# A change to a kernel

A Trainium2 kernel in raw Bass. Each change is traced through the code before it is run; then its result is given, and at the end why.

## The inputs

From the reference program:

~~~python
kernel_name = 'mk_gnn_ffn_d2_gnn_r8_2027c5'
~~~

The reference program's inputs, by name, type and shape:

~~~text
x: float32 [1250, 512]
src: int32 [41250]
dst: int32 [41250]
L0_gnn_wc: float32 [512, 512]
L0_gnn_wn: float32 [512, 512]
L0_gnn_bias: float32 [512]
L0_ffn_ln_g: float32 [512]
L0_ffn_ln_b: float32 [512]
L0_ffn_Wq: float32 [512, 512]
L0_ffn_Wk: float32 [512, 512]
L0_ffn_Wv: float32 [512, 512]
L0_ffn_Wo: float32 [512, 512]
L0_ffn_qn_g: float32 [64]
L0_ffn_kn_g: float32 [64]
L0_ffn_gate_W: float32 [512, 8]
L0_ffn_gate_b: float32 [8]
L0_ffn_W1: float32 [8, 512, 256]
L0_ffn_b1: float32 [8, 256]
L0_ffn_W2: float32 [8, 256, 512]
L0_ffn_b2: float32 [8, 512]
L1_gnn_W_self: float32 [512, 512]
L1_gnn_W_neigh: float32 [512, 512]
L1_gnn_bias: float32 [512]
L1_gnn_gamma: float32 [512]
L1_gnn_beta: float32 [512]
L1_ffn_pos_w: float32 [512, 1, 3]
L1_ffn_pos_b: float32 [512]
L1_ffn_qkv_w: float32 [1536, 512]
L1_ffn_qkv_b: float32 [1536]
L1_ffn_wo_w: float32 [512, 512]
L1_ffn_wo_b: float32 [512]
~~~

## The kernel

This version passes the check below. Parts that the changes do not touch are left out, as marked.

~~~python
from contextlib import ExitStack
import concourse.bass as bass
from concourse import mybir
F32 = mybir.dt.float32
F16 = mybir.dt.float16
F32R = mybir.dt.float32r
I32 = mybir.dt.int32
ALU = mybir.AluOpType
ACT = mybir.ActivationFunctionType
AX_X = mybir.AxisListType.X
P = 128
N = 1250
NT = (N + P - 1) // P
NP = NT * P
TAIL = N - (NT - 1) * P
D = 512
KD = D // P
H = 8
DH = D // H
HP = H // 2
NE = 41250
ET = (NE + P - 1) // P
EG = (ET + P - 1) // P
# ... lines 24 to 43 left out
BANK = 512
# ... lines 45 to 63 left out
def graph_in(nc, m, io, space, wc, own, hi, lo, ahead):
# ... lines 65 to 84 left out
    for t in range(ET):
        for kind, at in (("cols", cols_at), ("own", own_at)):
            if t in at:
                side[kind, at[t]] = len(order)
                order.append((kind, at[t]))
# ... lines 90 to 93 left out
    with ExitStack() as ctx:
        s = Stage(nc, m, ctx, "gi")
        (s_made, s_zeroed, s_blank, s_edges, s_nodes, s_small, s_wc, s_base, s_split, s_flag, s_keyed, s_cols,
         s_lined, s_flagged, s_onehot, s_used, s_closed, s_drained, s_flipped, s_kept, s_shift, s_mean, s_var, s_inv,
# ... lines 98 to 101 left out
        raw = space("raw", 69632, [P, 2, EG, P], I32)
        part = space("part", 72704, [P, 2, EG, P], I32)
        key = space("key", 75776, [P, 4, EG, P])
        ends = space("ends", 81920, [P, 3, EG * P])
# ... lines 106 to 108 left out
        tile_i = space("tile_i", 96992, [P, EG], I32)
        base = space("base", 97024, [P, EG])
        worst = space("worst", 97056, [P, 3])
# ... lines 112 to 117 left out
        ps_f = s.psum("ps_f", [P, 3 * BANK])
        ps_s = s.psum("ps_s", [P, 2, BANK])
        ps_w = ps_s[0:1, 0, :]
# ... lines 121 to 125 left out
        def _(sp):
            sp.wait_ge(s_blank, 2)
            for n, name in enumerate(("src", "dst")):
                e = io[name]
                for g in range(EG):
                    rows = min(P, full - g * P)
                    sp.dma_start(raw[0:rows, n, g, :], e[g * P * P:(g * P + rows) * P].rearrange(
# ... lines 133 to 138 stand in the diff
                sp.dma_start(vec[:, :], io[small].rearrange("(a d) -> a d", a=1).broadcast_to([P, D])
                             ).then_inc(s_small, 16)
            sp.dma_start(m.v_b[:, :], io["L1_ffn_qkv_b"][2 * D:3 * D].rearrange("(a d) -> a d", a=1)
                         .broadcast_to([P, D])).then_inc(s_small, 16)
            for dst, src in ahead[1]:
# ... lines 144 to 147 left out
        def _(pool):
            pool.iota(tile_i[:, :], [[P, EG]], base=0, channel_multiplier=1).then_inc(s_made, 1)
            pool.memset(m.identf[:, :], 0.0).then_inc(s_made, 1)
            pool.wait_ge(s_made, 2)
            pool.affine_select(out=m.identf[:, :], in_=m.identf[:, :], compare_op=ALU.not_equal, fill=1.0,
# ... lines 153 to 166 left out
            pool.tensor_tensor(m.shift[:, :], st[:, 1, :], m.scale[:, :], ALU.mult).then_inc(s_scaled, 1)
# ... lines 168 to 171 left out
        def _(dve):
            dve.memset(raw[:, 0, :, :], AWAY).then_inc(s_blank, 1)
            dve.memset(raw[:, 1, :, :], N - 1).then_inc(s_blank, 1)
            dve.memset(m.X[:, NT - 1, :], 0.0).then_inc(s_zeroed, 1)
            dve.memset(none[:, :], 0.0).then_inc(s_blank, 1)
            dve.wait_ge(s_made, 1)
            dve.tensor_scalar(tile_i[:, :], tile_i[:, :], SLOPE, None, ALU.mult).then_inc(s_base, 1)
# ... lines 179 to 181 left out
            dve.tensor_scalar(base[:, :], tile_i[:, :], float(-REACH), 0.0, ALU.add, ALU.max).then_inc(s_base, 1)
            dve.wait_ge(s_base, 3)
            dve.tensor_scalar(base[:, :], base[:, :], float(N - WIN), None, ALU.min).then_inc(s_base, 1)
            dve.wait_ge(s_made, 4)
            dve.tensor_copy(m.ruler[:, :], ruler_i[:, :]).then_inc(s_base, 1)
            dve.tensor_copy(m.ident16[:, :], m.identf[:, :]).then_inc(s_base, 1)
            dve.wait_ge(s_edges, 16 * 2 * (EG + 1))
            dve.tensor_scalar(part[:, 0, :, :], raw[:, 0, :, :], P - 1, None, ALU.bitwise_and).then_inc(s_split, 1)
            dve.tensor_scalar(part[:, 1, :, :], raw[:, 0, :, :], 7, None, ALU.arith_shift_right).then_inc(s_split, 1)
# ... lines 191 to 208 stand in the diff
            dve.tensor_scalar(flag[:, 1:2], flag[:, 0:1], -1e6, None, ALU.is_gt).then_inc(s_flag, 1)
# ... lines 210 to 216 stand in the diff
            def one_hot(u, b_of, m_of, width):
                dve.tensor_scalar(hot_b[:, u, :], m.ruler[:, 0:P], b_of, None, ALU.is_equal)
                dve.tensor_scalar(hot_m[:, u, 0:width], m.ruler[:, 0:width], m_of, None, ALU.is_equal
                                  ).then_inc(s_onehot, 1)
            def invert():
                dve.wait_ge(s_var, NT + 1)
# ... lines 223 to 228 stand in the diff
                    with dve.Fori(chunks[0], chunks[-1] + 1) as c:
                        with dve.Fori(0, ET) as t:
                            dve.wait_ge(s_used, c * ET + t + 1)
                            one_hot(0, ends[:, 0, bass.ds(t, 1)], ends[:, 2, bass.ds(t, 1)], CW)
                        dve.wait_ge(s_used, c * ET + ET + 1)
                        dve.tensor_scalar(ends[:, 2, :], ends[:, 2, :], float(-CW), None, ALU.add
                                          ).then_inc(s_shift, 1)
                        dve.wait_ge(s_shift, c + 1)
            with dve.Else():
                for t in range(ET):
# ... lines 239 to 242 left out
                    one_hot(t % HOTS, ends[:, 0, t:t + 1], ends[:, 1, t:t + 1], WIN * NT)
        @block.tensor
        def _(pe):
            def flip(j):
                if j:
                    pe.wait_ge(s_kept, j)
                for a in range(NT):
                    mm = pe.matmul(ps_f[:, a * P:(a + 1) * P], m.AT[:, a, j * P:(j + 1) * P], m.ident16[:, :],
                                   start=True, stop=True)
                mm.then_inc(s_flipped, 1)
            def open_side(kind, n):
                v = side[kind, n]
# ... lines 255 to 257 left out
            def turn_rows(t):
                bank = open_side("cols", t)
                pe.wait_ge(s_rows, t + 1)
                for k in range(KD):
                    mm = pe.transpose(bank[:, k * P:(k + 1) * P], xn[:, t % XR, k * P:(k + 1) * P], m.identf[:, :])
# ... lines 263 to 270 left out
                mm.then_inc(s_side, 1)
            def beside(t):
                if t in cols_at:
                    turn_rows(cols_at[t])
# ... lines 275 to 288 stand in the diff
            pe.wait_ge(s_flagged, 1)
# ... lines 290 to 295 stand in the diff
                        pe.wait_ge(s_drained, c - CHUNKS + 1)
                    pe.matmul(bank[:, 0:CW], none[:, :], m.ruler[:, 0:CW], start=True, stop=False)
                    with pe.Fori(0, ET) as t:
                        pe.wait_ge(s_onehot, t + (c * ET + 1))
# ... lines 300 to 331 left out
                    for c0, j in flips_at.get(t, ()):
                        pe.wait_ge(s_drained, c0 + 1)
                        flip(j)
        @block.scalar
# ... lines 336 to 341 stand in the diff
            act.dma_start(m.X[0:TAIL, NT - 1, :], x[(NT - 1) * P:N, :]).then_inc(s_nodes, 16)
            def mean():
                act.wait_ge(s_nodes, 64)
                for t in range(NT):
                    act.activation(hi[:, t, :], m.X[:, t, :], ACT.Copy, accum_out=st[:, 0, t:t + 1]
# ... lines 347 to 349 left out
            def variance(ts):
                act.wait_ge(s_mean, NT + 1)
                for t in ts:
                    act.activation(hi[:, t, :], m.X[:, t, :], ACT.Square, bias=st[:, 1, t:t + 1],
# ... lines 354 to 359 left out
            def normed(t):
# ... lines 361 to 364 left out
                act.activation(xn[:, t % XR, :], m.X[:, t, :], ACT.Identity, bias=m.shift[:, t:t + 1],
                               scale=m.scale[:, t:t + 1]).then_inc(s_rows, 1)
                act.wait_ge(s_rows, t + 1)
                act.copy(hi[:, t, :], xn[:, t % XR, :]).then_inc(s_high, 1)
            def keep_cols(t):
# ... lines 370 to 373 left out
                act.copy(xt[:, t % XT, :, :], ps_s[:, v % 2, :].rearrange("p (k c) -> p k c", k=KD)
                         ).then_inc(s_side_kept, 1)
            def keep_own(t):
                v = side["own", t]
                act.wait_ge(s_side, v + 1)
                act.copy(own[:, t, :], ps_s[:, v % 2, :]).then_inc(s_side_kept, 1)
            def keep_flip(j):
                act.wait_ge(s_flipped, j + 1)
                act.activation(m.A[:, j, :], ps_f[:, 0:NP], ACT.Copy, accum_out=m.deg_d[:, j:j + 1]
                               ).then_inc(s_kept, 1)
            for t in range(ET):
                if t == 10:
                    mean()
                elif t == 22:
# ... lines 388 to 408 left out
def causal_layer(nc, m, io, space, wqkv, gains, QO, KT, V, ahead):
# ... lines 410 to 413 left out
    groups, before = [], [0]
# ... lines 415 to 426 left out
    with ExitStack() as ctx:
# ... lines 428 to 461 left out
        ps_o = banks[:, 7, 0:P]
# ... lines 463 to 467 left out
        def _(sp):
# ... lines 469 to 482 left out
            for half in range(2):
                sp.wait_ge(s_fetched[half], 64 * HP)
# ... lines 485 to 521 left out
        def _(pe):
            def turn_x(t):
                pe.wait_ge(s_rows, t + 1)
                if t:
                    pe.wait_ge(s_cols, t)
# ... lines 527 to 529 left out
            def project(t, n, done):
                pe.wait_ge(s_cols, t + 1)
# ... lines 532 to 565 left out
            def scores(n):
# ... lines 567 to 569 left out
                if h == 0:
                    pe.wait_ge(s_staged_k, 2)
# ... lines 572 to 592 left out
            def weigh(v):
# ... lines 594 to 599 left out
                last = before[pairs[v][1] + 1] - 1
                pe.wait_ge(s_kept_a, kept_upto["act"][last])
                if kept_upto["dve"][last]:
                    pe.wait_ge(s_kept_d, kept_upto["dve"][last])
# ... lines 604 to 620 left out
        def _(act):
# ... lines 622 to 640 left out
            def keep_v(t):
                act.wait_ge(s_v_ps, t + 1)
                act.copy(V[:, t, :], ps_v).then_inc(s_v_kept, 1)
# ... lines 644 to 669 left out
            def keep(n):
                for g, (a, w) in enumerate(groups[n]):
                    q = before[n] + g
                    if kept_by[q] == "act":
                        act.wait_ge(s_turned, q + 1)
                        w = -(-w // P) * P
                        act.copy(turned(n)[:, a:a + w], ps_t(q)[:, 0:w]).then_inc(s_kept_a, 1)
# ... lines 677 to 690 left out
        def _(dve):
            def scale_cols(t):
# ... lines 693 to 698 left out
                ins.then_inc(s_cols, 1)
# ... lines 700 to 716 left out
            dve.tensor_scalar(gains[:, 2 * KD + 1:2 * KD + 2], gains[:, 2 * KD + 1:2 * KD + 2], float(DH) ** 0.5,
                              None, ALU.mult).then_inc(s_gained, 1)
# ... lines 719 to 726 left out
            dve.tensor_copy(kh[:, 0, :], kl[:, 0, :].bitcast(F32)).then_inc(s_staged_k, 1)
            dve.wait_ge(s_staged_k, 1)
            dve.tensor_tensor(kl[:, 0, :], kl[:, 0, :].bitcast(F32), kh[:, 0, :].bitcast(F32), ALU.subtract
                              ).then_inc(s_staged_k, 1)
            def largest(n):
# ... lines 732 to 735 left out
                dve.tensor_tensor(own, own, m.causal[:, 0:w - t * P], ALU.add).then_inc(s_masked, 1)
# ... lines 737 to 770 left out
def experts(nc, m, io, space, QO, wo, gw, gb, b1, b2, s_early, early_done, w1, w2, AT, at_kept, ahead):
# ... lines 772 to 796 left out
    with ExitStack() as ctx:
# ... lines 798 to 907 left out
        def _(act):
            def keep(G, u, to):
                w = GROUPS[G][1]
                act.wait_ge(s_h_ps, u + 1)
                act.copy(to[:, 0:w], h_bank(u)[:, 0:w]).then_inc(s_h_free, 1)
# ... lines 913 to 945 left out
        def _(dve):
            def gates(G):
# ... lines 948 to 958 left out
                dve.tensor_reduce(total, gx[:, 1, 0:nr, :], AX_X, ALU.add).then_inc(s_step, 1)
# ... lines 960 to 962 left out
                dve.tensor_tensor(g[:, t0:t0 + nr, :], gx[:, 1, 0:nr, :], inv.unsqueeze(2).broadcast_to([P, nr, EX]),
                                  ALU.mult).then_inc(s_gate, 1)
# ... lines 965 to 970 left out
            def add(G, e):
                for t in tiles(G):
                    n = rows(t)
                    x_t = m.X[0:n, t, :]
                    v = x_use[e, t]
                    dve.wait_ge(s_x_ps, v + 1)
                    if e == "b2":
                        dve.tensor_tensor(x_t, x_t, x_bank(v)[0:n, :], ALU.add).then_inc(s_x_free, 1)
                    else:
                        dve.wait_ge(s_x_free, v - len(tiles(G)) + 1)
                        dve.scalar_tensor_tensor(out=x_t, in0=x_bank(v)[0:n, :], scalar=g[0:n, t, e:e + 1], in1=x_t,
                                                 op0=ALU.mult, op1=ALU.add).then_inc(s_x_free, 1)
            for G in range(NG):
# ... lines 984 to 986 left out
                add(G, "b2")
                for e in range(EX):
                    add(G, e)
# ... lines 990 to 992 left out
                for t in tiles(G):
                    dve.bn_stats(m.stats[:, t, :], m.X[:, t, :])
def top_layer(nc, m, io, space, raw_qk, raw_v, taps, qb, s_ahead, ahead_done, out):
# ... lines 996 to 1000 left out
    scale = float(D) ** -0.5
    v_groups = [range(0, 4), range(4, 8), range(8, NT)]
    turns = [0, KD, 2 * KD, 1, KD + 1, 2 * KD + 1, 2, KD + 2, 2 * KD + 2, 3, KD + 3, 2 * KD + 3]
    qk_jobs = [[("q", 0)], [("k", 0)], [("q", 1)], [("k", 1)], [("q", 2), ("k", 2)]]
    work_at, kept_after, jobs_before = {}, {}, {}
    for i in range(1, HP):
        for v, job in enumerate(qk_jobs):
# ... lines 1008 to 1015 stand in the diff
        if n in work_at:
            jobs += 1
# ... lines 1018 to 1032 stand in the diff
        QO = space("tl_QO", 0, [P, KD, NP])
        KT = space("tl_KT", 20480, [P, 2, NP])
# ... lines 1035 to 1041 stand in the diff
        qs = space("tl_qs", 86016, [P, 2, NP], F32R)
        kh = space("tl_kh", 96256, [P, 2, NP], F32R)
        kl = space("tl_kl", 106496, [P, 2, NP], F32R)
        qh = space("tl_qh", 116736, [P, NP], F32R)
        ex = space("tl_ex", 121856, [P, EXS, NP])
# ... lines 1047 to 1056 left out
        ps_t, ps_o = banks[:, 6, :], banks[:, 7, :]
# ... lines 1058 to 1062 left out
        def proj_bank(t):
            return banks[:, t % 6, :]
# ... lines 1065 to 1068 left out
        def _(sp):
            sp.wait_ge(s_first_kept, 6)
            for i in range(HP):
                for half in range(2):
                    r = slice(half * DH, (half + 1) * DH)
                    if i:
                        sp.wait_ge(s_job_kept, qk_kept[i])
                        sp.wait_ge(s_scored, (2 * i + half - 1) * NT)
                    for arrived, rows in ((kl, KT[r, i % 2:i % 2 + 1, :]), (qs, QO[r, i:i + 1, :])):
# ... lines 1078 to 1089 stand in the diff
                sp.dma_start(out[t * P:t * P + rows, :], m.X[0:rows, t, :]).then_inc(s_stored, 16)
            sp.wait_ge(s_stored, 16 * NT)
        @block.gpsimd
        def _(pool):
            upper, lower = slice(0, DH), slice(DH, P)
            def stage(hi, step):
# ... lines 1096 to 1102 left out
                elif step == 1:
                    op = pool.tensor_tensor(kl[:, half, :], kl[:, half, :].bitcast(F32),
                                            kh[:, half, :].bitcast(F32), ALU.subtract)
                elif step == 2:
                    op = pool.tensor_copy(qh[lower, :], qs[lower, half, :].bitcast(F32))
                elif step == 3:
# ... lines 1109 to 1114 left out
            def negate(n):
                pool.wait_ge(s_max, n + 1)
                pool.tensor_scalar(negm[:, n:n + 1], m8[:, n % TOPS, 0:1], -1.0, None, ALU.mult).then_inc(s_negm, 1)
# ... lines 1118 to 1124 left out
            def normalise(j):
# ... lines 1126 to 1129 left out
                pool.tensor_tensor(QO[r, i, t * P:(t + 2) * P], ot[r, j % 2, :], spread_to[r, j % 2, :], ALU.mult
                                   ).then_inc(s_normed, 1)
                pool.wait_ge(s_normed, j + 1)
# ... lines 1133 to 1137 left out
            for n in range(TN + 4):
                if n < TN:
                    negate(n)
                if 0 <= n - 1 < TN:
                    subtract(n - 1)
                if n >= 5 and n % 2:
                    normalise((n - 5) // 2)
# ... lines 1145 to 1150 stand in the diff
        @block.tensor
        def _(pe):
            def turn_weight(v):
                b = turns[v]
                raw = raw_v[:, b - 2 * KD, :] if b >= 2 * KD else raw_qk[:, b, :]
                if v >= 2:
                    pe.wait_ge(s_w_kept, v - 1)
                for k in range(KD):
                    mm = pe.transpose(banks[:, v % 2, k * P:(k + 1) * P], raw[:, k * P:(k + 1) * P], m.identf[:, :])
                mm.then_inc(s_w_turned, 1)
            def turn_rows(t):
# ... lines 1162 to 1164 left out
                for k in range(KD):
                    mm = pe.transpose(banks[:, 2 + t % 2, k * P:(k + 1) * P], zn[:, t % 3, k * P:(k + 1) * P],
                                      m.identf[:, :])
# ... lines 1168 to 1188 left out
            for job in qk_jobs:
                for name, c in job:
# ... lines 1191 to 1197 left out
            for v, ts in enumerate(v_groups):
                if v >= 2:
                    pe.wait_ge(s_job_kept, v - 1)
                project_v(banks[:, 7 - v % 2, :], 0, ts).then_inc(s_job, 1)
            def scores(n):
                i, half, t = place(n)
                if n == 0:
                    pe.wait_ge(s_staged_k, 2)
# ... lines 1206 to 1209 left out
                for part in (kh, kl):
                    for a, w in pieces(N):
                        mm = pe.matmul(logits(n)[:, a:a + w], qs[:, half, t * P:(t + 1) * P],
                                       part[:, half, a:a + w], start=(part is kh), stop=(part is kl))
                mm.then_inc(s_scored, 1)
            def spread(j):
# ... lines 1216 to 1218 left out
                for u in range(2):
                    mm = pe.matmul(ps_t[r, (2 + u) * P:(3 + u) * P],
                                   inv[:, 2 * j + u:2 * j + u + 1].broadcast_to([P, DH]), m.identf[:, :],
                                   start=True, stop=True)
                return mm
            def turn(n, g):
                if g == 0:
                    pe.wait_ge(s_probs, n + 1)
                    if n == 0:
                        pe.wait_ge(s_job_kept, len(v_groups))
# ... lines 1229 to 1231 left out
                for b in range(w // P):
                    mm = pe.transpose(ps_t[:, b * P:(b + 1) * P], ex[:, n % EXS, a + b * P:a + (b + 1) * P],
                                      m.identf[:, :])
# ... lines 1235 to 1237 left out
            def weigh(j, ks):
                h = 2 * j // NT
                if ks[0] == 0:
                    pe.wait_ge(s_kept, NG * (2 * j + 2))
                    pe.wait_ge(s_job_kept, kept_after[2 * j + 3])
                    if j:
                        pe.wait_ge(s_drained, 2 * j)
                for k in ks:
                    for u in range(2):
                        mm = pe.matmul(ps_o[u * DH:(u + 1) * DH, 0:P],
# ... lines 1248 to 1250 left out
                if ks[-1] == NT - 1:
                    mm.then_inc(s_weighed, 1)
            def job(n, part):
                kind, i, what = work_at[n]
                if part == 0:
                    if n >= 5:
# ... lines 1257 to 1263 stand in the diff
                    else:
                        name, c = what[part // 2]
                        for k in (2 * (part % 2), 2 * (part % 2) + 1):
                            mm = project_qk(ps_o[:, part // 2 * 256:], i, name, c, k)
                elif kind == "v":
# ... lines 1269 to 1278 stand in the diff
                pe.wait_ge(s_normed, (TN - NT + t) // 2 + 1)
                b = (t // 3) % 2
                pe.wait_ge(s_exp, TN - 1 + b)
# ... lines 1282 to 1289 stand in the diff
            scores(0)
            for n in range(TN + 3):
                back = n - 2
                even = n >= 4 and n % 2 == 0
# ... lines 1294 to 1297 left out
                if n in work_at:
                    job(n, 0)
                if 0 <= back < TN:
                    turn(back, 1)
                if n in work_at:
                    job(n, 1)
# ... lines 1304 to 1307 left out
                if n in work_at:
                    job(n, 2)
                    job(n, 3)
# ... lines 1311 to 1315 left out
                elif n == TN:
                    project(2)
                    project(3)
                elif n == TN + 1:
# ... lines 1320 to 1324 left out
        def _(act):
            def normed(t):
                if t >= 3:
                    act.wait_ge(s_x_turned, t - 2)
                act.activation(zn[:, t % 3, :], m.X[:, t, :], ACT.Identity, bias=m.shift[:, t:t + 1],
                               scale=m.scale[:, t:t + 1]).then_inc(s_zn, 1)
            def keep_rows(t):
                act.wait_ge(s_x_turned, t + 1)
                act.copy(z[:, :, t * P + 1:(t + 1) * P + 1],
# ... lines 1334 to 1343 left out
            def keep_qk(bank, i, name, c, done):
                a, w = cuts[c]
                if name == "q":
                    act.activation(QO[:, i, a:a + w], bank[:, 0:w], ACT.Identity, scale=scale, bias=qb[:, i:i + 1]
# ... lines 1348 to 1351 left out
            def keep_v(bank, i, ts):
                act.copy(V[:, i % 2, ts[0]:ts[-1] + 1, :],
                         bank[:, 0:len(ts) * P].rearrange("p (t c) -> p t c", c=P)).then_inc(s_job_kept, 1)
            def keep_job(n):
                kind, i, what = work_at[n]
                act.wait_ge(s_job, jobs_before[n] + 1)
                if kind == "qk":
                    if i >= 2:
                        for half in range(2):
                            act.wait_ge(s_fetched[half], 64 * (i - 1))
                    for name, c in what:
                        keep_qk(ps_o[:, 256:512] if name == "k" and len(what) == 2 else ps_o, i, name, c, s_job_kept)
                elif kind == "v":
# ... lines 1365 to 1371 stand in the diff
            normed(1)
            for t in range(NT):
                if t + 2 < NT:
                    normed(t + 2)
# ... lines 1376 to 1381 left out
            for job in qk_jobs:
                for name, c in job:
# ... lines 1384 to 1386 left out
            for v, ts in enumerate(v_groups):
                act.wait_ge(s_job, v + 1)
# ... lines 1389 to 1404 left out
            def keep(n, g):
# ... lines 1406 to 1409 left out
                if g == NG - 1 and n % 2:
                    j = n // 2
                    if j >= 2:
                        act.wait_ge(s_normed, j - 1)
                    act.copy(pt[:, n % PTS, a:a + w], ps_t[:, 0:w])
                    i, half, t = place(n)
                    r = slice(half * DH, (half + 1) * DH)
                    act.copy(spread_to[r, j % 2, :], ps_t[r, w:w + 2 * P]).then_inc(s_kept, 1)
                else:
                    act.copy(pt[:, n % PTS, a:a + w], ps_t[:, 0:w]).then_inc(s_kept, 1)
            def drain(j):
# ... lines 1421 to 1423 left out
                if j >= 2:
                    act.wait_ge(s_normed, j - 1)
                for u in range(2):
                    act.copy(ot[r, j % 2, u * P:(u + 1) * P], ps_o[u * DH:(u + 1) * DH, 0:P]).then_inc(s_drained, 1)
# ... lines 1428 to 1446 left out
        def _(dve):
# ... lines 1448 to 1451 left out
            def sides(c):
# ... lines 1453 to 1458 left out
                for v, tap in enumerate((0, 2)):
                    for k in range(KD):
# ... lines 1461 to 1464 left out
                        dve.scalar_tensor_tensor(out=ct[:, k, a:a + w], in0=z[:, k, a + tap:a + tap + w],
                                                 scalar=taps[:, k, tap:tap + 1], in1=ct[:, k, a:a + w],
                                                 op0=ALU.mult, op1=ALU.add).then_inc(s_conv, 1)
            dve.wait_ge(s_ahead, ahead_done)
            dve.memset(z[:, :, 0:1], 0.0).then_inc(s_edge, 1)
            dve.tensor_scalar(qb[:, 0:KD], qb[:, 0:KD], scale, None, ALU.mult)
            dve.tensor_scalar(taps[:, :, 1:2], taps[:, :, 1:2], 1.0, None, ALU.add).then_inc(s_tapped, 1)
# ... lines 1472 to 1477 left out
            dve.tensor_copy(kh[:, 0, :], kl[:, 0, :].bitcast(F32)).then_inc(s_staged_k, 1)
            dve.wait_ge(s_staged_k, 1)
            dve.tensor_tensor(kl[:, 0, :], kl[:, 0, :].bitcast(F32), kh[:, 0, :].bitcast(F32), ALU.subtract
                              ).then_inc(s_staged_k, 1)
# ... lines 1482 to 1499 left out
                largest(n)
                if n >= 2 and n % 2 == 0:
                    invert(n // 2 - 1)
            invert(TN // 2 - 1)
# ... lines 1504 to 1509 stand in the diff
    return [range(0, 4), range(4, 8), range(8, NT)]
def graph_out(nc, m, space, hi, lo, own, wn, s_wn, wn_done, spill):
    CUTS = pieces(NP)
    with ExitStack() as ctx:
        s = Stage(nc, m, ctx, "go")
        (s_spilled, s_summed, s_kept_v, s_kept_a, s_near, s_biased, s_owned, s_sums, s_inv, s_added, s_seen, s_aggr,
         s_root, s_step) = s.signals(
            "spilled summed kept_v kept_a near biased owned sums inv added seen aggr root step")
# ... lines 1518 to 1529 left out
        def _(pool):
            for t in range(NT):
                pool.tensor_tensor(own[:, t, :], own[:, t, :], m.bias0[:, :], ALU.add).then_inc(s_biased, 1)
                pool.wait_ge(s_biased, t + 1)
                pool.tensor_tensor(m.X[:, t, :], m.X[:, t, :], own[:, t, :], ALU.add).then_inc(s_owned, 1)
        @block.tensor
        def _(pe):
            def gather(c):
                a, w = CUTS[c]
                for f in range(KD):
                    if c:
                        pe.wait_ge(s_kept_a if f % 2 else s_kept_v, 2 * (c - 1) + f // 2 + 1)
                    for t in range(NT):
                        for part in (hi, lo):
                            mm = pe.matmul(ps_a[:, f, 0:w], part[:, t, f * P:(f + 1) * P], m.A[:, t, a:a + w],
                                           start=(t == 0 and part is hi), stop=(t == NT - 1 and part is lo))
                    mm.then_inc(s_summed, 1)
            def near(t):
                pe.wait_ge(s_kept_a, 2 * (t // 4) + 2)
                pe.wait_ge(s_kept_v, 2 * (t // 4) + 2)
                if t >= 2:
                    pe.wait_ge(s_added, t - 1)
# ... lines 1552 to 1564 left out
        def _(act):
            def keep(c):
                a, w = CUTS[c]
                for f in (1, 3):
                    act.wait_ge(s_summed, KD * c + f + 1)
                    act.copy(agg[:, f, a:a + w], ps_a[:, f, 0:w]).then_inc(s_kept_a, 1)
# ... lines 1571 to 1583 left out
        def _(dve):
# ... lines 1585 to 1589 left out
            def add(t):
                dve.wait_ge(s_near, t + 1)
                dve.wait_ge(s_owned, t + 1)
                dve.scalar_tensor_tensor(out=m.X[:, t, :], in0=ps_n[:, t % 2, :], scalar=inv[:, t:t + 1],
                                         in1=m.X[:, t, :], op0=ALU.mult, op1=ALU.add).then_inc(s_added, 1)
                dve.wait_ge(s_added, t + 1)
                dve.bn_stats(m.stats[:, t, :], m.X[:, t, :]).then_inc(s_seen, 1)
            def scales(i):
# ... lines 1598 to 1605 left out
                dve.tensor_tensor(tmp[:, 1, a:b], m.mv[:, a:b, 1], m.scale[:, a:b], ALU.mult).then_inc(s_step, 1)
                dve.wait_ge(s_step, 6 * i + 2)
                dve.tensor_tensor(tmp[:, 1, a:b], tmp[:, 1, a:b], m.scale[:, a:b], ALU.mult).then_inc(s_step, 1)
# ... lines 1609 to 1611 left out
                dve.tensor_tensor(m.scale[:, a:b], m.scale[:, a:b], tmp[:, 3, a:b], ALU.mult).then_inc(s_step, 1)
                dve.wait_ge(s_step, 6 * i + 5)
                dve.scalar_tensor_tensor(out=m.shift[:, a:b], in0=m.mv[:, a:b, 0], scalar=-1.0, in1=m.scale[:, a:b],
                                         op0=ALU.mult, op1=ALU.mult).then_inc(s_step, 1)
            for a in range(NT):
                dve.tensor_reduce(m.deg_s[:, a:a + 1], m.AT[:, a, :], AX_X, ALU.add).then_inc(s_sums, 1)
            dve.wait_ge(s_sums, NT)
            dve.tensor_tensor(inv[:, :], m.deg_s[:, :], m.padded[:, :], ALU.add).then_inc(s_inv, 1)
# ... lines 1620 to 1634 left out
def graph_last(nc, m, space, raw_ws, raw_wn, s_weights, weights_done, ahead):
    CUTS = pieces(NP)
    XR, XT = 3, 2
    with ExitStack() as ctx:
# ... lines 1639 to 1670 left out
        def _(pool):
# ... lines 1672 to 1675 left out
            for t in range(NT):
                pool.wait_ge(s_own_kept, t + 1)
                pool.tensor_tensor(own[:, t, :], own[:, t, :], m.bias1[:, :], ALU.add).then_inc(s_biased, 1)
                pool.wait_ge(s_rows, t + 1)
                pool.tensor_tensor(m.X[:, t, :], m.X[:, t, :], m.beta1[:, :], ALU.add).then_inc(s_biased, 1)
        @block.tensor
        def _(pe):
            def turn_rows(t):
                pe.wait_ge(s_rows, t + 1)
                if t >= 2:
                    pe.wait_ge(s_cols, t - 1)
# ... lines 1687 to 1689 left out
            def turn_weight(w):
                raw, _out, b = weights[w]
# ... lines 1692 to 1696 left out
            def own_rows(t):
                if t == 0:
                    pe.wait_ge(s_w_kept, KD)
                pe.wait_ge(s_cols, t + 1)
# ... lines 1701 to 1720 left out
            def near(t):
# ... lines 1722 to 1725 left out
                else:
                    pe.wait_ge(s_added, t - 1)
# ... lines 1728 to 1749 left out
        def _(act):
            def normed(t):
# ... lines 1752 to 1757 left out
                act.copy(hi[:, t, :], xn[:, t % XR, :]).then_inc(s_high, 1)
            def keep_own(t):
                act.wait_ge(s_own, t + 1)
                act.copy(own[:, t, :], ps_n[:, t % 2, :]).then_inc(s_own_kept, 1)
            def keep(c):
                a, w = CUTS[c]
                for f in (1, 3):
                    act.wait_ge(s_summed, KD * c + f + 1)
                    act.copy(agg[:, f, a:a + w], ps_a[:, f, 0:w]).then_inc(s_kept_a, 1)
# ... lines 1767 to 1795 left out
        def _(dve):
# ... lines 1797 to 1804 left out
            def keep_cols(t):
# ... lines 1806 to 1808 left out
                dve.tensor_copy(xt[:, t % XT, :, :], ps_t[:, t % 2, :, :]).then_inc(s_cols, 1)
# ... lines 1810 to 1814 left out
            def moments(t):
# ... lines 1816 to 1819 left out
                dve.scalar_tensor_tensor(out=h[:, t % 3, :], in0=ps_n[:, t % 2, :], scalar=inv[:, t:t + 1],
                                         in1=own[:, t, :], op0=ALU.mult, op1=ALU.add).then_inc(s_added, 1)
                dve.wait_ge(s_added, t + 1)
# ... lines 1823 to 1825 left out
            def affine(t):
                ht = h[:, t % 3, :]
                dve.wait_ge(s_aggr, t + 1)
                dve.scalar_tensor_tensor(out=ht, in0=ht, scalar=mv[:, t, 0:1], in1=m.gamma1[:, :],
                                         op0=ALU.subtract, op1=ALU.mult).then_inc(s_step, 1)
# ... lines 1831 to 1834 left out
                dve.scalar_tensor_tensor(out=m.X[:, t, :], in0=ht, scalar=sc[:, 1, t:t + 1], in1=m.X[:, t, :],
                                         op0=ALU.mult, op1=ALU.add).then_inc(s_done, 1)
                dve.wait_ge(s_done, t + 1)
                dve.bn_stats(m.stats[:, t, :], m.X[:, t, :]).then_inc(s_seen2, 1)
            def scales(i):
# ... lines 1840 to 1846 left out
                dve.scalar_tensor_tensor(out=m.shift[:, a:b], in0=m.mv[:, a:b, 0], scalar=-1.0, in1=m.scale[:, a:b],
                                         op0=ALU.mult, op1=ALU.mult).then_inc(s_step2, 1)
            for t in range(NT):
                dve.bn_aggr(m.mv[:, t, :], m.stats[:, t, :]).then_inc(s_mv, 1)
            dve.tensor_tensor(inv[:, :], m.deg_d[:, :], m.padded[:, :], ALU.add).then_inc(s_inv, 1)
# ... lines 1852 to 1854 left out
            dve.scalar_tensor_tensor(out=m.shift[:, :], in0=m.mv[:, :, 0], scalar=-1.0, in1=m.scale[:, :],
                                     op0=ALU.mult, op1=ALU.mult).then_inc(s_scaled, 1)
# ... lines 1857 to 1886 left out
def rows_of(w):
    return w.rearrange("(k p) n -> p k n", p=P)
# ... lines 1889 to 1894 left out
        self.X = sb("X", [P, NT, D])
        self.identf = sb("identf", [P, P])
# ... lines 1897 to 1908 left out
        self.bias0, self.bias1, self.gamma1, self.beta1, self.wo_b, self.v_b = (
            sb(name, [P, D]) for name in ("bias0", "bias1", "gamma1", "beta1", "wo_b", "v_b"))
def build(nc, io, out):
    with ExitStack() as whole, nc.allow_non_contiguous_dma(reason="vectors of a few hundred elements"):
        m = Memory(nc, whole)
        floor = TOP - nc.sbuf_bytes_remaining
        def space(name, at, shape, dt=F32):
            return nc.alloc_sbuf_tensor_at(name, shape, dt, offset=floor + at)
# ... lines 1917 to 1937 left out
        QO = space("QO", 0, [P, KD, NP])
        KT = space("KT", 20480, [P, KD, NP])
        V = space("V", 40960, [P, NT, D])
        wo = space("wo0", 128000, [P, KD, D])
# ... lines 1942 to 1981 left out
def kernel(**inputs):
# ... lines 1983 to 1986 left out
    arrays, io = {}, {}
    for name in _INS:
        a = np.ascontiguousarray(inputs[name])
        arrays[f"in_{name}"] = a
        io[name] = nc.dram_tensor(f"in_{name}", a.shape, mybir.dt.from_np(a.dtype), kind="ExternalInput").ap()
# ... lines 1992 to 1995 left out
~~~

## The check

Each version is built for the chip and then run in the instruction-level simulator with its race detector on. The run must end, and the outputs must be finite and agree with the reference within bounds. A version can fail by a data race, a semaphore race, a deadlock, NaN or inf, wrong values, a read of memory that it has not written, or a refusal by the build. The simulator fills memory that was never written with NaN and refuses most reads of bytes that still belong to an earlier tile.

## Change 1, to the kernel above

~~~diff
--- before.py
+++ after.py
@@ -133,6 +133,7 @@
                         "(t p) -> t p", p=P)).then_inc(s_edges, 16)
                 sp.dma_start(raw[last_p:last_p + 1, n, last_g, 0:rest], e[full * P:NE].rearrange(
                     "(a p) -> a p", a=1)).then_inc(s_edges, 16)
+            sp.wait_ge(s_edges, 16 * 2 * (EG + 1))
             sp.dma_start(wc[:, :, :], rows_of(io["L0_gnn_wc"])).then_inc(s_wc, 16)
             for vec, small in ((m.bias0, "L0_gnn_bias"), (m.bias1, "L1_gnn_bias"), (m.gamma1, "L1_gnn_gamma"),
                                (m.beta1, "L1_gnn_beta"), (m.wo_b, "L1_ffn_wo_b")):
@@ -191,18 +192,16 @@
             dve.wait_ge(s_base, 4)
             dve.tensor_tensor(key[:, 3, :, :], raw[:, 1, :, :], base[:, :].unsqueeze(2).broadcast_to([P, EG, P]),
                               ALU.subtract).then_inc(s_split, 1)
+            dve.tensor_copy(key[:, 0, :, :], part[:, 0, :, :]).then_inc(s_split, 1)
             dve.wait_ge(s_split, 3)
+            dve.scalar_tensor_tensor(out=key[:, 1, :, :], in0=key[:, 3, :, :], scalar=float(NT), in1=part[:, 1, :, :],
+                                     op0=ALU.mult, op1=ALU.add).then_inc(s_split, 1)
             drel = key[:, 3, :, :].rearrange("p g e -> p (g e)")
             dve.tensor_reduce(worst[:, 0:1], drel, AX_X, ALU.max).then_inc(s_flag, 1)
             dve.tensor_reduce(worst[:, 1:2], drel, AX_X, ALU.min, negate=True).then_inc(s_flag, 1)
             dve.wait_ge(s_flag, 2)
             dve.scalar_tensor_tensor(out=worst[:, 2:3], in0=worst[:, 0:1], scalar=float(1 - WIN), in1=worst[:, 1:2],
                                      op0=ALU.add, op1=ALU.max).then_inc(s_flag, 1)
-            dve.tensor_copy(key[:, 0, :, :], part[:, 0, :, :]).then_inc(s_split, 1)
-            dve.scalar_tensor_tensor(out=key[:, 1, :, :], in0=key[:, 3, :, :], scalar=float(NT), in1=part[:, 1, :, :],
-                                     op0=ALU.mult, op1=ALU.add).then_inc(s_split, 1)
-            dve.scalar_tensor_tensor(out=key[:, 2, :, :], in0=raw[:, 1, :, :], scalar=float(NT), in1=part[:, 1, :, :],
-                                     op0=ALU.mult, op1=ALU.add).then_inc(s_split, 1)
             dve.wait_ge(s_lined, 1)
             dve.tensor_reduce(flag[:, 0:1], ps_w[:, 0:P], AX_X, ALU.max).then_inc(s_flag, 1)
             dve.wait_ge(s_flag, 4)
@@ -210,7 +209,7 @@
             dve.wait_ge(s_flag, 5)
             dve.tensor_copy(flag_i[:, :], flag[:, 1:2]).then_inc(s_flagged, 1)
             dve.wait_ge(s_keyed, 1)
-            dve.tensor_copy(ends[:, :, :].rearrange("p n e -> p (n e)"), ps_f[:, 0:3 * EG * P]).then_inc(s_cols, 1)
+            dve.tensor_copy(ends[:, 0:2, :].rearrange("p n e -> p (n e)"), ps_f[:, 0:2 * EG * P]).then_inc(s_cols, 1)
             dve.wait_ge(s_cols, 1)
             dve.wait_ge(s_flagged, 1)
             dve.wait_ge(s_base, 6)
@@ -223,6 +222,11 @@
                 dve.reciprocal(m.scale[:, :], st[:, 3, :]).then_inc(s_inv, 1)
             scattered = dve.value_load(flag_i[0:1, 0:1], min_val=0, max_val=1)
             with dve.If(scattered):
+                dve.scalar_tensor_tensor(out=key[:, 2, :, :], in0=raw[:, 1, :, :], scalar=float(NT),
+                                         in1=part[:, 1, :, :], op0=ALU.mult, op1=ALU.add).then_inc(s_split, 1)
+                dve.wait_ge(s_keyed, 2)
+                dve.tensor_copy(ends[:, 2, :], ps_f[:, 2 * EG * P:3 * EG * P]).then_inc(s_cols, 1)
+                dve.wait_ge(s_cols, 2)
                 for chunks in (range(0, 3), range(3, NC)):
                     if chunks[0]:
                         invert()
@@ -275,14 +279,14 @@
                 if t in own_at:
                     own_rows(own_at[t])
             pe.wait_ge(s_made, 3)
-            pe.wait_ge(s_flag, 3)
-            pe.transpose(ps_w[:, 0:P], worst[:, 2:3], m.identf[:, :]).then_inc(s_lined, 1)
-            pe.wait_ge(s_split, 6)
-            for n in range(3):
+            pe.wait_ge(s_split, 5)
+            for n in range(2):
                 for g in range(EG):
                     c = (n * EG + g) * P
                     mm = pe.transpose(ps_f[:, c:c + P], key[:, n, g, :], m.identf[:, :])
             mm.then_inc(s_keyed, 1)
+            pe.wait_ge(s_flag, 3)
+            pe.transpose(ps_w[:, 0:P], worst[:, 2:3], m.identf[:, :]).then_inc(s_lined, 1)
             pe.wait_ge(s_cols, 1)
             pe.wait_ge(s_blank, 3)
             pe.wait_ge(s_made, 7)
@@ -290,6 +294,12 @@
             pe.matmul(ps_w[0:1, 0:1], none[:, 0:1], none[:, 0:1], start=True, stop=True).then_inc(s_used, 1)
             scattered = pe.value_load(flag_i[0:1, 0:1], min_val=0, max_val=1)
             with pe.If(scattered):
+                pe.wait_ge(s_split, 6)
+                for g in range(EG):
+                    c = (2 * EG + g) * P
+                    mm = pe.transpose(ps_f[:, c:c + P], key[:, 2, g, :], m.identf[:, :])
+                mm.then_inc(s_keyed, 1)
+                pe.wait_ge(s_cols, 2)
                 for c in range(NC):
                     bank = ps_c[:, c % CHUNKS, :]
                     if c >= CHUNKS:
@@ -336,6 +346,7 @@
         def _(act):
             x = io["x"]
             act.wait_ge(s_zeroed, 1)
+            act.wait_ge(s_edges, 16 * 2 * (EG + 1))
             for a in (0, 3, 6):
                 act.dma_start(m.X[:, a:a + 3, :], x[a * P:(a + 3) * P, :].rearrange("(t p) d -> p t d", p=P)
                               ).then_inc(s_nodes, 16)
@@ -1008,8 +1019,11 @@
             work_at[2 * NT * (i - 1) + 1 + 2 * v] = ("qk", i, job)
         for v, ts in enumerate(v_groups):
             work_at[2 * NT * (i - 1) + 11 + 2 * v] = ("v", i, ts)
+    EARLY = 8
     for b in range(KD):
-        work_at[61 + 2 * b] = ("wo", b, None)
+        work_at[57 + 2 * b] = ("wo", b, None)
+    for t in range(EARLY):
+        work_at[65 + 2 * t] = ("out", t, None)
     evictions, jobs = len(v_groups), len(v_groups)
     for n in range(TN + 4):
         kept_after[n - 1], jobs_before[n] = evictions, jobs
@@ -1018,15 +1032,15 @@
             evictions += len(work_at[n][2]) if work_at[n][0] == "qk" else 1
     qk_kept = [None] + [kept_after[2 * NT * (i - 1) + 1 + 2 * (len(qk_jobs) - 1)] for i in range(1, HP)]
     v_kept = [len(v_groups)] + [kept_after[2 * NT * (i - 1) + 11 + 2 * (len(v_groups) - 1)] for i in range(1, HP)]
-    qkv_jobs = jobs_before[61]
+    qkv_jobs = jobs_before[57]
     with ExitStack() as ctx:
         s = Stage(nc, m, ctx, "tl")
         (s_zn, s_w_turned, s_w_kept, s_x_turned, s_x_kept, s_edge, s_tapped, s_mid, s_conv, s_first, s_first_kept,
-         s_job, s_job_kept, s_wo_in, s_staged_k,
+         s_job, s_job_kept, s_wo_in, s_added, s_staged_k,
          s_fetched_0, s_fetched_1, s_staged, s_scored, s_max, s_negm, s_read, s_max2, s_topped, s_exp, s_rest,
          s_sum, s_inv, s_blank, s_probs, s_turned, s_kept, s_weighed, s_drained, s_normed, s_biased,
          s_projected, s_final, s_stored) = s.signals(
-            "zn w_turned w_kept x_turned x_kept edge tapped mid conv first first_kept job job_kept wo_in staged_k "
+            "zn w_turned w_kept x_turned x_kept edge tapped mid conv first first_kept job job_kept wo_in added staged_k "
             "fetched_0 fetched_1 staged scored max negm read max2 topped exp rest sum inv blank probs turned kept "
             "weighed drained normed biased projected final stored")
         s_fetched = (s_fetched_0, s_fetched_1)
@@ -1035,7 +1049,8 @@
         V = space("tl_V", 30720, [P, 2, NT, P])
         ct = space("tl_ct", 40960, [P, KD, NP])
         wt = space("tl_wt", 61440, [P, KD, 3 * D])
-        raw_wo = space("tl_raw_wo", 40960, [P, KD, D])
+        raw_wo = (m.bias0, m.bias1, m.gamma1, m.beta1)
+        partial = space("tl_partial", 40960, [P, EARLY, D])
         wo = space("tl_wo", 61440, [P, KD, D])
         z = space("tl_z", 96256, [P, KD, NP + 2])
         zn = space("tl_zn", 86016, [P, 3, D])
@@ -1078,12 +1093,12 @@
                         for to in range(2):
                             sp.dma_start(arrived[to * DH:(to + 1) * DH, half:half + 1, :].bitcast(F32), rows
                                          ).then_inc(s_fetched[half], 16)
-                    if (i, half) == (3, 0):
-                        sp.wait_ge(s_job, qkv_jobs)
-                        sp.dma_start(raw_wo[:, :, :], rows_of(io["L1_ffn_wo_w"])).then_inc(s_wo_in, 16)
+                    if (i, half) == (0, 1):
+                        for b in range(KD):
+                            sp.dma_start(raw_wo[b][:, :], io["L1_ffn_wo_w"][b * P:(b + 1) * P, :]).then_inc(s_wo_in, 16)
             for half in range(2):
                 sp.wait_ge(s_fetched[half], 64 * HP)
-            sp.wait_ge(s_wo_in, 16)
+            sp.wait_ge(s_wo_in, 16 * KD)
             for t in range(NT):
                 rows = P if t < NT - 1 else TAIL
                 sp.wait_ge(s_final, t + 1)
@@ -1145,6 +1160,11 @@
                 hi, step = (n + 8) // NT, (n + 8) % NT
                 if 0 < hi < 2 * HP and step < 5:
                     stage(hi, step)
+                if n - 2 in work_at and work_at[n - 2][0] == "out":
+                    t = work_at[n - 2][1]
+                    pool.wait_ge(s_job_kept, kept_after[n - 2])
+                    pool.tensor_tensor(m.X[:, t, :], m.X[:, t, :], partial[:, t, :], ALU.add).then_inc(s_added, 1)
+                    pool.wait_ge(s_added, t + 1)
                 if n < NT:
                     pool.tensor_tensor(m.X[:, n, :], m.X[:, n, :], m.wo_b[:, :], ALU.add).then_inc(s_biased, 1)
                     pool.wait_ge(s_biased, n + 1)
@@ -1257,7 +1277,9 @@
                         pe.wait_ge(s_drained, 2 * ((n - 3) // 2))
                     pe.wait_ge(s_job_kept, kept_after[n - 1])
                     if kind == "wo":
-                        pe.wait_ge(s_wo_in, 16)
+                        pe.wait_ge(s_wo_in, 16 * KD)
+                    if kind == "out":
+                        pe.wait_ge(s_normed, (2 * HP - 3) * NT // 2 + i // 2 + 1)
                 if kind == "qk":
                     if len(what) == 1:
                         mm = project_qk(ps_o, i, what[0][0], what[0][1], part)
@@ -1269,10 +1291,15 @@
                     if part >= len(what):
                         return
                     mm = project_v(ps_o[:, (what[part] - what[0]) * P:], i, what[part:part + 1])
+                elif kind == "wo":
+                    mm = pe.transpose(ps_o[:, part * P:(part + 1) * P], raw_wo[i][:, part * P:(part + 1) * P],
+                                      m.identf[:, :])
                 else:
-                    mm = pe.transpose(ps_o[:, part * P:(part + 1) * P], raw_wo[:, i, part * P:(part + 1) * P],
-                                      m.identf[:, :])
-                last = len(what) - 1 if kind == "v" else KD - 1
+                    if part >= HP - 1:
+                        return
+                    mm = pe.matmul(ps_o, QO[:, part, i * P:(i + 1) * P], wo[:, part, :], start=(part == 0),
+                                   stop=(part == HP - 2))
+                last = len(what) - 1 if kind == "v" else HP - 2 if kind == "out" else KD - 1
                 if part == last:
                     mm.then_inc(s_job, 1)
             def project(t):
@@ -1282,8 +1309,9 @@
                 pe.wait_ge(s_read, TN - 1 + b)
                 if t >= 6:
                     pe.wait_ge(s_final, t - 5)
-                for k in range(KD):
-                    mm = pe.matmul(proj_bank(t), QO[:, k, t * P:(t + 1) * P], wo[:, k, :], start=(k == 0),
+                ks = range(HP - 1, KD) if t < EARLY else range(KD)
+                for k in ks:
+                    mm = pe.matmul(proj_bank(t), QO[:, k, t * P:(t + 1) * P], wo[:, k, :], start=(k == ks[0]),
                                    stop=(k == KD - 1))
                 mm.then_inc(s_projected, 1)
             pe.wait_ge(s_blank, 1)
@@ -1365,7 +1393,10 @@
                     if i >= 2:
                         act.wait_ge(s_weighed, (i - 1) * NT)
                     keep_v(ps_o, i, what)
+                elif kind == "out":
+                    act.copy(partial[:, i, :], ps_o).then_inc(s_job_kept, 1)
                 else:
+                    act.wait_ge(s_job, qkv_jobs)
                     act.copy(wo[:, :, i * P:(i + 1) * P], ps_o.rearrange("p (k c) -> p k c", k=KD)
                              ).then_inc(s_job_kept, 1)
             normed(0)
@@ -1504,6 +1535,8 @@
             for t in range(NT):
                 x_t = m.X[:, t, :]
                 dve.wait_ge(s_biased, t + 1)
+                if t < EARLY:
+                    dve.wait_ge(s_added, t + 1)
                 dve.wait_ge(s_projected, t + 1)
                 dve.tensor_tensor(x_t, x_t, proj_bank(t), ALU.add).then_inc(s_final, 1)
 def scale_groups():
~~~

### Trace

1. The diff, hunk by hunk.
 - (a) SP waits `s_edges` at 128 before the `wc` load.
 - (b) On DVE, the `key[:, 0]` copy moves above `wait_ge(s_split, 3)`, `key[:, 1]` moves up to just below it, and `key[:, 2]` leaves.
 - (c) `ends` is filled only in rows 0:2.
 - (d) The DVE `If` builds `key[:, 2]` and `ends[:, 2]`.
 - (e) PE waits `s_split` at 5, transposes two key groups, and only then transposes `worst` into `ps_w`.
 - (f) The PE `If` transposes the third key group.
 - (g) ACT waits `s_edges` before the x loads.
 - (h) In the top layer, wo jobs move to n = 57..63 and eight "out" jobs sit at n = 65..79.
 - (i) Semaphore `s_added` is new, `raw_wo` becomes four bias vectors, and `partial` sits at 40960.
 - (j) SP loads wo at (0, 1).
 - (k) Pool adds `partial` into X.
 - (l) PE, ACT and DVE handle "out" jobs, and `project` uses only k = 3 for t < 8.

2. (a) and (g): can the new waits hang? NE = 41250 gives 322 full columns and EG = 3. Each of two arrays has 3 + 1 DMAs, so 8·16 = 128. SP issues all of them before its wait, and needs only `s_blank` 2 from DVE's first memsets. ACT waits on SP and DVE, neither of which needs x there. The count closes at 128.

3. (b): the new DVE order as issued:
 - `part[:, 0]` write, split 1
 - `part[:, 1]` write, split 2
 - `dve.wait_ge(s_base, 4)`
 - `key[:, 3]` write, split 3
 - `dve.tensor_copy(key[:, 0, :, :], part[:, 0, :, :])`, split 4
 - `dve.wait_ge(s_split, 3)`
 - `key[:, 1]`, split 5
The question is what orders the copy's read of `part[:, 0]` after its write. The write signals only `s_split`, and no wait on `s_split` lies before the copy. `wait_ge(s_base, 4)` is met by instructions issued before the split. The printed lines are contiguous here, so no hidden wait stands between them. In the old order the copy stood under `wait_ge(s_split, 3)`.

4. Does the same queue suffice? The Trainium skill's VectorE page says that the DRAIN does not make a same-engine read-after-write safe, and asks for a semaphore. It also measures that one intervening DVE op removes the stale read. Here two intervene (`part[:, 1]`, `key[:, 3]`), so silicon values would probably be right, but no semaphore orders the pair. The surrounding code waits on its own engine across even larger distances. `wait_ge(s_base, 4)` guards `base` with four DVE ops in between, and `wait_ge(s_base, 6)` guards `m.ruler` after a long run of ops. A detector that orders only through semaphores reports the read of `part[:, 0]`. This suspicion stays open as a finding.

5. `key[:, 1]` reads `key[:, 3]` (3) and `part[:, 1]` (2), both covered by the wait at 3. The fourth increment is already issued, but all increments come from one in-order queue, so 3 still means the first three. `worst` reads `key[:, 3]` below the same wait.

6. (c), (e): PE waits `s_split` 5, covering key 0 and 1. It then writes `ps_f` columns 0..767, and `s_keyed` is 1. DVE waits for `s_lined` first; PE reaches it after `s_flag` 3, which DVE sets without PE. No cycle. `ps_w` is rewritten by the `none` matmul only after `wait_ge(s_flagged, 1)`, which closes the read by DVE.

7. (d), (f): the branch issues `key[:, 2]`, split 6. PE waits for 6 and transposes into columns 768..1151. `s_keyed` 2 releases the copy to `ends[:, 2]`, and `s_cols` 2 releases both engines. In the other branch `one_hot` uses `ends` rows 0 and 1 only. Whether other buffers overlay `raw` or `part` there is in lines left out.

8. (h): TN = 80. QKV jobs end at n = 55, wo takes 57, 59, 61, 63, and out takes 65..79. `jobs_before[57]` = 3 + 24 = 27, the old value. Each out job adds one job and one eviction, matching one `s_job` and one `s_job_kept` increment.

9. (i), (j): four DMAs give 64 and both waits ask for `16 * KD`. Rows b·128.. land in `raw_wo[b]`, the same layout as before. The bias vectors are last used in the printed graph stages, which precede this one. `partial` takes 16384 bytes, 40960..57344, inside dead `ct` (to 61440). Its first write at job 65 follows `s_job` ≥ 32, past the 27 that read `ct`. `wo` over `wt` is likewise behind 27 jobs.

10. (l), PE: job 65 waits drained 62, `kept_after[64]` (all wo evictions in) and normed 5·10//2 + 0 + 1 = 26, which is head 5's first pair. The middle job t = 4 asks for 28, the last, t = 7, for 29. Pool normalises j = 29 at its n = 63. Parts 0, 1, 2 start, continue and stop in bank 7 with 512 columns; part 2 increments and part 3 returns. Weigh uses that bank only at even n, after `kept_after[2j+3]`.

11. (k): Pool at n = 67 waits `kept_after[65]`, and at n = 81 `kept_after[79]`. Its own `normalise((n-5)//2)` in that trip already depends on the weigh at PE trip n − 1, which waited for the same eviction. So the wait adds no cycle. Both inputs are SBUF, legal for Pool. DVE waits `s_added` t + 1 before its add into X.

12. `project` for t < 8 uses `range(3, 4)` with start and stop both true, and `partial` supplies k = 0..2. Tiles 8 and 9 use all four. The sum is whole.

13. Weighing: the top-layer part holds, and so do the branches in `graph_in` as far as printed. The one fault is the unguarded DVE read of `part[:, 0]` in step 3, met early on every schedule. The forecast is a data race reported there. The remaining doubt is whether the detector accepts same-engine order.

Verdict before the run: it fails with a data race (chance of passing: 24 in 100).

### Result

The version failed with a data race.

~~~text
RaceCondition: Single-core race (core 0)
READ(part_60) without proper synchronization with prior op WRITE(part_60) which is DVE instruction #11, but this READ is only synchronized with DVE instructions through #8.
Prior Instruction I-168 : DVE TensorScalarPtr wait:S[gi1_edges]>=128 out=[dt.int32@part_60_set:[[768, 128], [1, 384]]] in=[dt.int32@raw_59_set:[[768, 128], [1, 384]], 127] op0=AluOpType.bitwise_and reverse0=False op1=AluOpType.bypass reverse1=False apply_transpose=False is_tensor_scalar_addr=False is_scalar_tensor_tensor=False is_tensor_tensor_scan=False negate_second_output=False  update:S[gi1_split]++1
Current Instruction I-172 : DVE TensorCopy out=[dt.float32@key_61_set:[[1536, 128], [1, 384]]] in=[dt.int32@part_60_set:[[768, 128], [1, 384]]]  update:S[gi1_split]++1
~~~

## Trying a fix

Step 3 found it: I-168 is #11, the write of `part[:, 0]`, and I-172 is the `key[:, 0]` copy. #8 is likely the `base` minimum behind `wait_ge(s_base, 4)`. The copy belongs below the existing `wait_ge(s_split, 3)`, which counts that write.

~~~diff
--- before.py
+++ after.py
@@ -193,6 +193,6 @@
             dve.tensor_tensor(key[:, 3, :, :], raw[:, 1, :, :], base[:, :].unsqueeze(2).broadcast_to([P, EG, P]),
                               ALU.subtract).then_inc(s_split, 1)
+            dve.wait_ge(s_split, 3)
             dve.tensor_copy(key[:, 0, :, :], part[:, 0, :, :]).then_inc(s_split, 1)
-            dve.wait_ge(s_split, 3)
             dve.scalar_tensor_tensor(out=key[:, 1, :, :], in0=key[:, 3, :, :], scalar=float(NT), in1=part[:, 1, :, :],
                                      op0=ALU.mult, op1=ALU.add).then_inc(s_split, 1)
~~~

The copy now stands under a wait that counts the writes of `part` and `key[:, 3]`. It still gives increment 4 and `key[:, 1]` gives 5, so the waits of PE at 5 and 6 are unchanged and no cycle arises. The risk is a second fault hidden so far, in buffers laid over `raw` or `part`, or in the top layer's new jobs; the printed counts there hold. Chance of passing: 76 in 100.

The patched version passed the check.

The pass confirms that with the copy below `wait_ge(s_split, 3)` the check reports no race, and that it met no second fault behind it, in `graph_in` or the top layer. Which branch on `scattered` the run took is not shown, so the pass alone does not clear both. The patch cures the fault. A wait at 1 would cover the read; the wait at 3 also holds the copy for `part[:, 1]` and `key[:, 3]`, as before the change. Counted back from #11 over the printed lines, #8 is the `base` minimum. The chip's behaviour stays unsettled.

## Why change 1 failed

The rule, shown by the message, is that order on the DVE queue is not synchronization: a read needs a wait or a drain that covers the write. Before change 1 the copy stood below `dve.wait_ge(s_split, 3)`.

On a chip, the Trainium skill's VectorE page says the DRAIN does not make a same-engine read-after-write safe, but also measured that one intervening DVE op removes the stale read. Two ops stand between here, so stale data is unlikely, though that measurement is no guarantee for these shapes; not run on a chip.

The trace in hindsight. Step 3 decided it, finding no wait on `s_split` before the copy, and step 4 tied that to a detector that orders by waits. Recounted, 128 in step 2, 27 and 32 in steps 8 and 9, and 26, 28 and 29 in step 10 hold. The failure settles the doubt in step 13: same-engine order is not accepted for this DVE pair. Step 7 left overlays of `raw` and `part` to lines left out, and step 9 took the last use of the bias vectors from printed stages; the pass of the patched version is consistent with both.

To carry over. When a DVE instruction is moved across a `wait_ge`, list each operand it reads and check that a wait or an explicit drain still above it covers that operand's write, even when both run on DVE.
